# A change to a kernel

A Trainium2 kernel in raw Bass. Each change is traced through the code before it is run; then its result is given, and at the end why.

## The inputs

From the reference program:

~~~python
kernel_name = 'mk_adaln_attn_ffn_d1_seqx_r8_a3d344'
~~~

The reference program's inputs, by name, type and shape:

~~~text
x: float32 [4, 256, 256]
fside_BxSxS_0: float32 [4, 256, 256]
cond_512: float32 [4, 64]
L0_cond_w: float32 [256]
L0_cond_u: float32 [256]
L0_attn_in_proj_w: float32 [256, 1160]
L0_attn_conv_weight: float32 [4, 512]
L0_attn_conv_bias: float32 [512]
L0_attn_A_log: float32 [8]
L0_attn_dt_bias: float32 [8]
L0_attn_D_param: float32 [8]
L0_attn_norm_scale: float32 [512]
L0_attn_out_proj_w: float32 [512, 256]
L0_cond2_w: float32 [256]
L0_cond2_u: float32 [256]
L0_ffn_w1: float32 [1024, 256]
L0_ffn_b1: float32 [1024]
L0_ffn_ln_g: float32 [1024]
L0_ffn_ln_b: float32 [1024]
L0_ffn_w2: float32 [256, 1024]
L0_ffn_b2: float32 [256]
~~~

## The kernel

This version passes the check below. Parts that the changes do not touch are left out, as marked.

~~~python
from contextlib import ExitStack
import numpy as np
import concourse.bass as bass
from concourse import mybir
F32 = mybir.dt.float32
BF16 = mybir.dt.bfloat16
ALU = mybir.AluOpType
ACT = mybir.ActivationFunctionType
AX_X = mybir.AxisListType.X
P = 128
ROUND = 12582912.0
EXP_CAP = 30.0
DEN_FLOOR = 1e-8
SCALE_FLOOR = 1e-5
EPS = 1e-5
# ... lines 16 to 43 stand in the diff
        def sem(name):
            return ctx.enter_context(nc.semaphore(name))
        banks = ctx.enter_context(nc.psum_tensor("banks", [P, 8, 512], F32))
        X = [banks[:, 0, :], banks[:, 1, :]]
        TB = banks[:, 2, :]
        SB = banks[:, 3, :]
        LB = [banks[:, 4, :], banks[:, 5, :]]
        LL = banks[:, 4:6, :]
        OB = [SB, TB]
        def decay_banks(b, c):
            return banks[:, 0:2, :] if b == B - 1 and c == 1 else LL
        def h_bank(i, g):
            return TB if i < 2 else X[g] if i % 2 == 0 else LB[g]
        YB = [banks[:, 6, :], banks[:, 7, :]]
        YT = [YB[1], SB]
        ident = sb("ident", [P, P])
        ones = sb("ones", [P, P])
# ... lines 61 to 70 stand in the diff
        fdec = sb("fdec", [P, B])
        fout = sb("fout", [P, B])
        rfout = sb("rfout", [P, B])
        ew = sb("ew", [P, 2 * CT])
        eew = sb("eew", [P, 2 * CT])
        decay = sb("decay", [P, 2, CT, B])
        heads = sb("heads", [P, 3, NH])
        expa = sb("expa", [P, NH])
# ... lines 79 to 86 stand in the diff
        w1T = sb("w1T", [P, CT, NI], BF16)
        w2T = sb("w2T", [P, IT, C], BF16)
# ... lines 89 to 100 stand in the diff
        Gs = sb("Gs", [P, 2, 2, CT * T])
        th = sb("th", [P, CT * T])
        RT = sb("RT", [P, 2, CT * T])
        uT = sb("uT", [P, 2, CT, T])
        R2 = sb("R2", [P, 3, TT, C])
        bce = sb("bce", [NS, 2 * T])
        bcf = sb("bcf", [NS, 2, 2 * T])
# ... lines 108 to 119 left out
        cv = sb("cv", [P, FT, T])
        vv = sb("vv", [P, 2, TT, DI])
        dv = sb("dv", [P, TT, DI])
        vs = sb("vs", [P, DI])
        zs = sb("zs", [P, 2, TT, DI])
        dec = sb("dec", [P, TT, NH, P])
        scm = sb("scm", [P, TT, P])
        st = sb("st", [NS, DI])
        yy = sb("yy", [P, TT, DI])
# ... lines 129 to 145 left out
        q1T = sb("q1T", [P, CT, B * T], BF16)
        Ef = E[:].rearrange("p b w k t -> p (b w k t)").rearrange("p (n i f) -> p n i f", n=3, i=2)
        U, G, Y = Ef[:, 0], Ef[:, 1], Ef[:, 2]
        def y_row(i):
            return Y[:, i % 3] if i % 3 < 2 else Fs[:].rearrange("p w k t -> p (w k t)")[:, 0:NI]
        TH = wn[:, 1, 0:NI]
        Q2 = wn[:, 0].rearrange("p (i f) -> p i f", i=2)
# ... lines 153 to 166 left out
        q2T = yzT[:].rearrange("p c f t -> p (c f t)").bitcast(BF16).rearrange("p (i k t) -> p i k t", i=2, k=IT)
        ot = sb("ot", [P, 2, C])
# ... lines 169 to 194 stand in the diff
        dts = sem("dts")
        dte_ok, la_ok = sem("dte_ok"), sem("la_ok")
# ... lines 197 to 212 left out
        hq_ok, q1_ok, q1_ps, q1T_ok = sem("hq_ok"), sem("q1_ok"), sem("q1_ps"), sem("q1T_ok")
# ... lines 214 to 222 left out
        LAST = B - 1
        def halves(bank):
# ... lines 225 to 263 stand in the diff
                load(out[i // TT, (i % TT) * P:(i % TT + 1) * P, :], ot[:, i % 2], out_st[i % 2])
            for i in range(2):
                sp.wait_ge(out_st[i], 16 * (NT // 2))
        @block.gpsimd
        def _(pool):
# ... lines 269 to 282 left out
            def times_v(b, w0, w1):
                pool.wait_ge(ek_ok, b + 1)
                if b >= 2:
# ... lines 286 to 292 stand in the diff
                pool.wait_ge(ev_ok, 2 * b + 2)
                pool.tensor_tensor(Fs[:, w], Fs[:, w], E[:, b % 2, 1 + w], ALU.add).then_inc(fe_ok, 1)
# ... lines 295 to 298 left out
            def second_ratio(b):
                pool.wait_ge(num_ok, b + 1)
                pool.wait_ge(recs_ok, b + 1)
                if b >= 1:
                    pool.wait_ge(r2_ps, b)
                pool.tensor_tensor(RT[:, 1], Fs[:, 1, 1], Gs[:, 1, 0], ALU.mult).then_inc(rat2_ok, 1)
            def log_decays(b, c):
# ... lines 306 to 308 left out
                pool.tensor_tensor(dec[:, c], tri[:].unsqueeze(1).broadcast_to([P, NH, P]),
                                   la[:, b % 2, c, :].unsqueeze(2).broadcast_to([P, NH, P]), ALU.mult)\
                    .then_inc(lt_ok, 1)
            def skip_term(b, c):
# ... lines 313 to 318 left out
                pool.tensor_tensor(by_head(dv[:, c]), by_head(vv[:, b % 2, c]),
                                   heads[:, 2, :].unsqueeze(2).broadcast_to([P, NH, HD]), ALU.mult).then_inc(dv_ok, 1)
# ... lines 321 to 324 left out
            def state_values(b):
# ... lines 326 to 329 left out
                pool.tensor_tensor(by_head(vs[:]), by_head(vv[:, b % 2, 0]),
                                   grow[:, 0, :].unsqueeze(2).broadcast_to([P, NH, HD]), ALU.mult).then_inc(vs_ok, 1)
            def rsqrt(mv, r, n, src, mid, done, k, scale, eps):
                pool.tensor_scalar(mv, src, scale, eps, ALU.mult, ALU.add).then_inc(mid, 1)
# ... lines 334 to 344 left out
            def quantise_h(b):
                pool.wait_ge(hq_ok, b + 1)
                pool.wait_ge(hss_ok, b + 1)
                for c in range(TT):
                    last = pool.tensor_scalar(h0[:, c], h0[:, c], hq[:, c:c + 1], ROUND, ALU.mult, ALU.add)
                last.then_inc(q1_ok, 1)
            def residual_bias(b):
                if b == 0:
                    pool.wait_ge(b2_in, 16)
                pool.wait_ge(x2_ok, b + 1)
                pool.tensor_tensor(xb2[:, TT * b:TT * b + TT, :], x2[:],
                                   b2b[:].unsqueeze(1).broadcast_to([P, TT, C]), ALU.add).then_inc(xb2_ok, 1)
# ... lines 357 to 391 left out
            for b in range(-1, B):
                now, proj, wkv = b >= 0, b + 1 <= LAST, b + 2 <= LAST
                if b >= 1:
                    norm_h(b - 1)
                if now and wkv:
# ... lines 397 to 399 left out
                if wkv:
# ... lines 401 to 404 left out
                if wkv:
# ... lines 406 to 414 left out
                if b == LAST:
                    ffn_bias(0)
# ... lines 417 to 425 stand in the diff
                    if b == -1:
                        log_decays(b + 1, 0)
# ... lines 428 to 437 left out
                if wkv:
# ... lines 439 to 441 left out
            ffn_step(3)
            for k in range(4, NT + 4):
# ... lines 444 to 459 stand in the diff
            def make_D(b):
                act.wait_ge(gs_ok, 2 * b)
                for w in range(2):
                    for ct in range(CT):
                        dst = D[:, w, 0:2 * CT * T].rearrange("p (k c t) -> p k c t", k=2, c=CT)[:, :, ct, :]
# ... lines 465 to 474 stand in the diff
                    act.wait_ge(h0_ok, b - 2)
                act.activation(R2[:, b % 3].rearrange("p a c -> p (a c)"), TB, ACT.Copy).then_inc(r2_ok, 1)
            def features(b):
# ... lines 478 to 481 left out
                act.activation(bce[:], X[0][0:NS, :], ACT.Exp).then_inc(bce_ok, 1)
# ... lines 483 to 486 left out
                act.activation(bcf[:, b % 2], X[0][0:NS, :], ACT.Identity, bias=1.0).then_inc(bcx_ok, 1)
                act.wait_ge(sm_ps, b + 1)
                act.activation(bte[:], X[1][:, TT * NH:TT * NH + NS], ACT.Exp).then_inc(bte_ok, 1)
                act.activation(sm[:, b % 2, 0:TT * NH], X[1][:, 0:TT * NH], ACT.Copy)
                act.activation(sm[:, b % 2, TT * NH:], X[1][:, TT * NH:TT * NH + NS], ACT.Identity, bias=1.0)\
                    .then_inc(sm_ok, 1)
            def conv_last_tap(b, i):
# ... lines 494 to 506 stand in the diff
                act.activation(dty[:], dta[:], ACT.Exp).then_inc(dte_ok, 1)
            def silu_z(b, c):
# ... lines 509 to 512 left out
            def silu_conv(b, c):
# ... lines 514 to 518 left out
                act.activation(vv[:, b % 2, c], X[c], ACT.Silu).then_inc(vv_ok, 1)
            def growths(b):
# ... lines 521 to 524 left out
                act.activation(grow[:].rearrange("p a h -> p (a h)"), SB[:, TT * P:TT * P + 2 * NH], ACT.Exp)\
# ... lines 526 to 531 left out
            def state(b):
# ... lines 533 to 535 left out
                act.activation(st[:], YB[0][0:NS, :], ACT.Copy).then_inc(st_ok, 1)
            def square_y(b, c):
# ... lines 538 to 542 left out
                act.activation(junk[:, c * DI:(c + 1) * DI], YT[c], ACT.Square,
                               accum_out=yss[:, c:c + 1]).then_inc(yss_ok, 1)
            def turned_y(b, c):
# ... lines 546 to 548 left out
                act.activation(yzT[:, c].rearrange("p a t -> p (a t)"), YT[c], ACT.Copy).then_inc(yzT_ok, 1)
            def gate_h(b):
# ... lines 551 to 553 left out
                act.activation(h0[:], x2[:], ACT.Tanh, scale=0.5).then_inc(hth_ok, 1)
            def square_h(b):
# ... lines 556 to 559 left out
                for c in range(TT):
                    last = act.activation(junk[:, c * C:(c + 1) * C], h0[:, c], ACT.Square, accum_out=hss[:, c:c + 1])
                last.then_inc(hss_ok, 1)
# ... lines 563 to 570 stand in the diff
            act.wait_ge(dve_cst, 2)
# ... lines 572 to 578 stand in the diff
            act.wait_ge(w2_in, 16)
# ... lines 580 to 599 stand in the diff
                    act.wait_ge(S_ok, i)
                act.activation(TH, U[:, i % 2], ACT.Tanh, scale=0.5).then_inc(TH_ok, 1)
            def ffn_gelu(i):
# ... lines 603 to 605 left out
                act.activation(G[:, i % 2], U[:, i % 2], ACT.Gelu, scale=0.5, accum_out=gsum[:, i:i + 1])\
                    .then_inc(G_ok, 1)
            def ffn_var(i):
# ... lines 609 to 611 left out
                act.activation(junk2[:], G[:, i % 2], ACT.Square, bias=nmu[:, i:i + 1], accum_out=gvar[:, i:i + 1])\
                    .then_inc(gvar_ok, 1)
            def ffn_scale(i):
                act.wait_ge(Wg_ok, i + 1)
                act.wait_ge(grs_ok, i + 1)
                act.activation(y_row(i), y_row(i), ACT.Copy, scale=grs[:, i:i + 1]).then_inc(Yr_ok, 1)
# ... lines 618 to 621 left out
            def ffn_turned(i, g):
# ... lines 623 to 625 left out
                act.activation(q2T[:, i % 2, 4 * g:4 * g + 4, :].rearrange("p a t -> p (a t)"), YB[g],
                               ACT.Identity, bias=-ROUND).then_inc(q2T_ok, 1)
# ... lines 628 to 648 left out
            for b in range(-1, B):
                now, proj, wkv = b >= 0, b + 1 <= LAST, b + 2 <= LAST
# ... lines 651 to 675 left out
                if b >= 1:
                    turned_q1(b - 1)
# ... lines 678 to 685 stand in the diff
                    ffn_tanh(2)
                if b == LAST - 1:
# ... lines 688 to 692 left out
                    turned_y(b, 1)
                if b == LAST:
# ... lines 695 to 701 stand in the diff
                    growths(b + 1)
                    decays(b + 1, 0)
# ... lines 704 to 719 left out
        def _(dve):
            dve.memset(mhalf[:], -0.5)
            dve.memset(ones[:], 1.0)
            dve.memset(D[:, :, 2 * CT * T:], 0.0)
# ... lines 724 to 736 stand in the diff
                        last = dve.tensor_scalar(E[:, b % 2, 1 + w, 0, ct * T:(ct + 1) * T],
                                                 vT[:, b % 2, ct * T:(ct + 1) * T], cols[:, r:r + 1], EXP_CAP,
                                                 ALU.add, ALU.min)
                last.then_inc(kmin_ok, 1)
            L = 2 * CT * T
            def flat(ap):
                return ap.rearrange("p k t -> p (k t)")
            def scans(b, w):
                e = flat(E[:, b % 2, 0])
                if w == 0:
                    dve.wait_ge(ev_ok, 2 * b + 1)
# ... lines 748 to 778 left out
            def ratio(b):
                dve.wait_ge(recs_ok, b + 1)
                if b >= 1:
                    dve.wait_ge(u_ok, b)
                dve.scalar_tensor_tensor(RT[:, 0], Fs[:, 0, 1], fout[:, b:b + 1], Gs[:, 0, 0], ALU.mult,
                                         ALU.mult).then_inc(rat_ok, 1)
            def gated(b):
                dve.wait_ge(th_ok, b + 1)
                dve.wait_ge(rat_ok, b + 1)
                if b >= 2:
# ... lines 789 to 795 stand in the diff
            dve.tensor_scalar(fdec[:], ctanh[:], 0.25, 0.75, ALU.mult, ALU.add).then_inc(dve_cst, 1)
            dve.wait_ge(ew_ok, 2)
            dve.wait_ge(dve_cst, 3)
            for w in range(2):
                for ct in range(CT):
                    last = dve.tensor_scalar(decay[:, w, ct, :], fdec[:], eew[:, w * CT + ct:w * CT + ct + 1], None,
                                             ALU.mult)
            last.then_inc(dec_ok, 1)
            dve.wait_ge(dec_ok, 1)
            dve.wait_ge(mask_ok, 1)
            for w in range(2):
                for ct in range(CT):
                    dst = D[:, w, 0:L].rearrange("p (k c t) -> p k c t", k=2, c=CT)[:, :, ct, :]
                    last = dve.tensor_scalar(dst, starts[:], decay[:, w, ct, 0:1], None, ALU.mult)
            last.then_inc(D_ok, 1)
            scans(0, 0)
            dve.reciprocal(rfout[:], fout[:])
            scans(0, 1)
# ... lines 814 to 821 stand in the diff
                .then_inc(wmean_ok, 1)
            dve.wait_ge(wmean_ok, 1)
            dve.reciprocal(wrec[:], wmean[:]).then_inc(wmean_ok, 1)
# ... lines 825 to 829 left out
            def clip_weights(i):
                dve.wait_ge(wrnd_ok, i + 1)
                dve.tensor_scalar(wn[:, i], wn[:, i], ROUND + 1.0, ROUND - 1.0, ALU.min, ALU.max).then_inc(wclip_ok, 1)
# ... lines 833 to 841 left out
            def conv_taps(b, i):
                dve.wait_ge(cv0_ok, 2 * b + i + 1)
                for n in range(2 * PAD):
                    back, j = n // 2 + 1, n % 2
                    ft = 2 * i + j
# ... lines 847 to 853 stand in the diff
                bias = heads[:, 1, :].unsqueeze(1).broadcast_to([P, TT, NH])
                logit = sm[:, b % 2, 0:TT * NH].rearrange("p (a h) -> p a h", a=TT)
# ... lines 856 to 862 stand in the diff
                        dve.wait_ge(dts, DT_STEPS * b + k)
                    if k == 2:
# ... lines 865 to 867 left out
                    if k == 0:
                        ins = dve.tensor_tensor(dtx[:], logit, bias, ALU.add)
# ... lines 870 to 893 left out
            def mask_scores(b):
                dve.wait_ge(sc_ps, b + 1)
                dve.wait_ge(grow_ok, b + 1)
                dve.tensor_tensor(scm[:], SB[:, 0:TT * P].rearrange("p (c s) -> p c s", c=TT),
                                  tri[:].unsqueeze(1).broadcast_to([P, TT, P]), ALU.mult).then_inc(scm_ok, 1)
            def attend(b, c):
                dve.wait_ge(scm_ok, b + 1)
                dve.wait_ge(dex_ok, TT * b + c + 1)
                dve.tensor_tensor(dec[:, c], dec[:, c], scm[:, c].unsqueeze(1).broadcast_to([P, NH, P]), ALU.mult)\
                    .then_inc(att_ok, 1)
            def y_scale(b):
# ... lines 905 to 907 left out
                dve.tensor_tensor(by_head(yy[:, 1]), by_head(YB[0]), grow[:, 1, :].unsqueeze(2).broadcast_to(
                    [P, NH, HD]), ALU.mult).then_inc(ty_ok, 1)
            def norm_gate(b, c):
# ... lines 911 to 916 left out
                dve.scalar_tensor_tensor(yy[:, c], YT[c], yr[:, c:c + 1], zs[:, b % 2, c],
                                         ALU.mult, ALU.mult)\
# ... lines 919 to 924 stand in the diff
                dve.tensor_tensor(x2[:], halves(YB[0]), xn[:, b], ALU.add).then_inc(x2_ok, 1)
            def ffn_in(b):
                dve.wait_ge(hth_ok, b + 1)
                dve.wait_ge(r2_ok, b + 1)
# ... lines 929 to 957 left out
            def ffn_mean(i):
                dve.wait_ge(G_ok, i + 1)
                dve.tensor_scalar(nmu[:, i:i + 1], gsum[:, i:i + 1], -1.0 / NI, None, ALU.mult).then_inc(nmu_ok, 1)
# ... lines 961 to 995 left out
            def ffn_out(i):
                dve.wait_ge(fo_ps, i + 1)
                dve.wait_ge(xb2_ok, B)
# ... lines 999 to 1024 left out
            for b in range(-1, B):
                now, proj, wkv = b >= 0, b + 1 <= LAST, b + 2 <= LAST
# ... lines 1027 to 1082 left out
                if wkv:
# ... lines 1084 to 1091 left out
                if wkv:
# ... lines 1093 to 1104 left out
        def _(pe):
            def turn(dst, src, n=P):
                return pe.transpose(dst, src, ident[0:n, 0:n])
            def mm(dst, lhsT, rhs, start, stop):
                return pe.matmul(dst, lhsT, rhs, start=start, stop=stop)
            def turn_4(dst, srcs):
# ... lines 1111 to 1134 stand in the diff
                    .then_inc(q1_ps, 1)
            def features(b):
                u = uT[:, b % 2]
                pe.wait_ge(u_ok, b + 1)
                if b >= 1:
                    pe.wait_ge(vv_ok, TT * b)
                for i, f in enumerate((B0, C0)):
                    for k in range(CT):
                        last = mm(X[0][0:NS, i * T:(i + 1) * T], inw[:, k, f:f + NS], u[:, k, :], k == 0, k == CT - 1)
                last.then_inc(bc_ps, 1)
                for c in range(TT):
                    for k in range(CT):
                        mm(X[1][:, c * NH:(c + 1) * NH], u[:, k, c * P:(c + 1) * P], inw[:, k, DT0:DT0 + NH], k == 0,
                           k == CT - 1)
                for k in range(CT):
                    last = mm(X[1][:, TT * NH:TT * NH + NS], u[:, k, 0:P], inw[:, k, B0:B0 + NS], k == 0, k == CT - 1)
                last.then_inc(sm_ps, 1)
            def conv_in(b):
                for i in range(2):
# ... lines 1154 to 1159 left out
                    for j in range(2):
                        for k in range(CT):
                            f = X0 + (2 * i + j) * P
                            last = mm(X[i][:, j * T:(j + 1) * T], inw[:, k, f:f + P], uT[:, b % 2, k, :], k == 0,
                                      k == CT - 1)
                    last.then_inc(xp_ps, 1)
            def gate_in(b):
                for c in range(TT):
                    if b >= 1:
                        pe.wait_ge(dex_ok, TT * b)
                    for k in range(CT):
                        last = mm(LB[c], uT[:, b % 2, k, c * P:(c + 1) * P], inw[:, k, Z0:Z0 + DI], k == 0,
                                  k == CT - 1)
                    last.then_inc(z_ps, 1)
            def conv_turns(b):
                pe.wait_ge(tap_ok, 4 * PAD * (b + 1))
                for c in range(TT):
                    turn_4(X[c], [cv[:, ft, c * P:(c + 1) * P] for ft in range(FT)]).then_inc(cvT_ps, 1)
            def scores(b):
                pe.wait_ge(bcf_ok, b + 1)
# ... lines 1180 to 1187 stand in the diff
                mm(SB[:, TT * P:TT * P + NH], late[:], la[:, b % 2, 0, :], True, True)
                mm(SB[:, TT * P + NH:TT * P + 2 * NH], tri[:], la[:, b % 2, 1, :], True, True).then_inc(sc_ps, 1)
            def log_decays(b, c):
# ... lines 1191 to 1197 left out
                for g in range(NH // HG):
                    heads_g = dec[:, c, g * HG:(g + 1) * HG, :].rearrange("p h s -> p (h s)")
                    last = mm(decay_banks(b, c)[:, g], late[:], heads_g, True, True)
                last.then_inc(ll_ps, 1)
            def within(b, c):
                dst = YT[c]
# ... lines 1204 to 1212 left out
                if c == 0:
                    mm(dst, ident[:], dv[:, 0], True, False)
                for h in range(NH):
                    last = mm(dst[:, h * HD:(h + 1) * HD], dec[:, c, h, :], vv[:, b % 2, c, h * HD:(h + 1) * HD],
                              c == 1 and h == 0, c == 0 and h == NH - 1)
                if c == 1:
                    pe.wait_ge(skip_ok, b + 1)
                    last = mm(dst, ident[:], yy[:, 1], False, True)
                last.then_inc(y_ps, 1)
            def state(b):
# ... lines 1223 to 1226 left out
                mm(YB[0][0:NS, :], sm[:, b % 2, TT * NH:], vs[:], True, True).then_inc(st_ps, 1)
            def between(b):
                pe.wait_ge(st_ok, b + 1)
                mm(YB[0], bcf[:, b % 2, T + P:T + 2 * P], st[:], True, True).then_inc(yi_ps, 1)
            def y_turns(b, c):
                pe.wait_ge(yz_ok, TT * b + c + 1)
                turn_4(YT[c], [yy[:, c, ft * P:(ft + 1) * P] for ft in range(FT)]).then_inc(yzT_ps, 1)
            def project(b):
# ... lines 1235 to 1237 left out
                for c in range(TT):
                    pe.wait_ge(yzT_ok, TT * b + c + 1)
                    for ft in range(FT):
                        last = mm(YB[0][:, c * C:(c + 1) * C], yzT[:, c, ft, :], outw[:, ft, :], ft == 0,
# ... lines 1242 to 1278 stand in the diff
                        pe.wait_ge(q1T_ok, i + 1)
                elif i < 4:
                    pe.wait_ge(dex_ok, TT * B)
                else:
                    pe.wait_ge(U_ok, 2 * (i - 1))
                for k in range(CT):
                    last = mm(h_bank(i, g), q1T[:, k, i * P:(i + 1) * P], w1T[:, k, g * 512:(g + 1) * 512], k == 0,
                              k == CT - 1)
                last.then_inc(h_ps, 1)
            def ffn_turns(i):
                pe.wait_ge(Q2_ok, i + 1)
                for g in range(2):
                    if i >= 1:
                        pe.wait_ge(q2T_ok, 2 * (i - 1) + g + 1)
                    else:
                        pe.wait_ge(x2_ok, B)
                    turn_4(YB[g], [Q2[:, i % 2, (4 * g + k) * P:(4 * g + k + 1) * P] for k in range(4)])\
                        .then_inc(q2_ps, 1)
            def ffn_down(i):
                if i >= 2:
                    pe.wait_ge(ot_ok, i - 1)
                for k in range(IT):
                    if k % 4 == 0:
                        pe.wait_ge(q2T_ok, 2 * i + k // 4 + 1)
                    last = mm(OB[i % 2][:, 0:C], q2T[:, i % 2, k, :], w2T[:, k, :], k == 0, k == IT - 1)
                last.then_inc(fo_ps, 1)
# ... lines 1305 to 1315 left out
            for b in range(-1, B):
                now, proj, wkv = b >= 0, b + 1 <= LAST, b + 2 <= LAST
# ... lines 1318 to 1339 left out
                    y_turns(b, 0)
                if b >= 1:
# ... lines 1342 to 1358 stand in the diff
                    y_turns(b, 1)
                if b == LAST - 1:
# ... lines 1361 to 1369 stand in the diff
                    log_decays(b + 1, 1)
            ffn_step(2)
            ffn_step(3)
# ... lines 1373 to 1389 stand in the diff
    args.append(nc.dram_tensor("out_0_dram", shape, F32, kind="ExternalOutput").ap())
    build(nc, *args)
    r = run_bass_kernel_spmd(nc, [arrays], core_ids=[0])
    return r.results[0]["out_0_dram"]
~~~

## The check

Each version is built for the chip and then run in the instruction-level simulator with its race detector on. The run must end, and the outputs must be finite and agree with the reference within bounds. A version can fail by a data race, a semaphore race, a deadlock, NaN or inf, wrong values, a read of memory that it has not written, or a refusal by the build. The simulator fills memory that was never written with NaN and refuses most reads of bytes that still belong to an earlier tile.

## Change 1, to the kernel above

~~~diff
--- before.py
+++ after.py
@@ -16,28 +16,28 @@
 RMS_EPS = 1e-6
 QMAX = 127.0
 ATANH = [1.0 / (2 * k + 1) for k in range(1, 8)]
-def build(nc, x, fside, cond, wkv1_w, wkv1_u, in_w, conv_w, conv_b, a_log, dt_bias, d_param, norm_scale,
-          out_w, wkv2_w, wkv2_u, w1, b1, ln_g, ln_b, w2, b2, out):
+def build(nc, x, xT, kT, cond, prm, hprm, in_w, out_w, w1, w2, b1, ln_g, ln_b, b2, out):
     B, T, C = x.shape
     TE = cond.shape[1]
-    TAPS, DI = conv_w.shape
-    NH = a_log.shape[0]
+    NH = hprm.shape[1]
+    DI = out_w.shape[0]
     HD = DI // NH
     NS = (in_w.shape[1] - 2 * DI - NH) // 2
-    NI = w1.shape[0]
+    NI = w1.shape[2]
     CT = C // P
     TT = T // P
     FT = DI // P
     IT = NI // P
     NT = B * TT
+    TAPS = (prm.shape[1] - 4 * CT - 2 * FT) // FT
     PAD = TAPS - 1
     Z0, X0, B0, C0, DT0 = 0, DI, 2 * DI, 2 * DI + NS, 2 * DI + 2 * NS
     HG = 512 // P
     assert CT == 2 and TT == 2 and C == 256 and DI == 512 and NS == 64 and NI == 1024
     R_W1, R_W2, R_U1, R_U2 = 0, CT, 2 * CT, 3 * CT
-    NR1 = 4 * CT
-    R_NS, R_CB, R_CV = 0, FT, 2 * FT
-    NR2 = R_CV + TAPS * FT
+    R_NS = 4 * CT
+    R_CB, R_CV = R_NS + FT, R_NS + 2 * FT
+    NR = R_CV + TAPS * FT
     with ExitStack() as ctx:
         def sb(name, shape, dt=F32):
             return ctx.enter_context(nc.sbuf_tensor(name, shape, dt))
@@ -61,10 +61,7 @@
         tri = sb("tri", [P, P])
         late = sb("late", [P, P])
         starts = sb("starts", [P, CT, T])
-        rows = sb("rows", [NR1, P])
-        cols = sb("cols", [P, NR1])
-        rows2 = sb("rows2", [NR2, P])
-        cols2 = sb("cols2", [P, NR2])
+        cols = sb("cols", [P, NR])
         condb = sb("condb", [P, B, TE])
         csum = sb("csum", [P, B])
         ctanh = sb("ctanh", [P, B])
@@ -79,8 +76,6 @@
         inw = sb("inw", [P, CT, in_w.shape[1]])
         outw = sb("outw", [P, FT, C])
         wn = sb("wn", [P, 2, NI * CT])
-        w1n = wn[:, 0].rearrange("p (a c) -> p a c", a=IT)
-        w2n = wn[:, 1].rearrange("p (a c) -> p a c", a=CT)
         wabs = sb("wabs", [P, 2])
         wmean = sb("wmean", [P, 2])
         wrec = sb("wrec", [P, 2])
@@ -89,12 +84,12 @@
         lnbb = sb("lnbb", [P, NI])
         b2b = sb("b2b", [P, C])
         mhalf = sb("mhalf", [P, 2])
-        kn = sb("kn", [P, B, TT, C])
-        b1b = kn[:, 0:2].rearrange("p b a c -> p (b a c)")
-        lngb = kn[:, 2:4].rearrange("p b a c -> p (b a c)")
+        vT = sb("vT", [P, B, CT * T])
+        xcT = sb("xcT", [P, B, CT * T])
+        b1b = vT[:, 0:2].rearrange("p b f -> p (b f)")
+        lngb = xcT[:, 0:2].rearrange("p b f -> p (b f)")
         xn = sb("xn", [P, B, TT, C])
         xb2 = xn[:].rearrange("p b a c -> p (b a) c")
-        vT = sb("vT", [P, 2, CT * T])
         E = sb("E", [P, 2, 3, 2, CT * T])
         D = sb("D", [P, 2, 2 * CT * T + 1])
         Fs = sb("Fs", [P, 2, 2, CT * T])
@@ -169,26 +164,25 @@
         k_in = [sem(f"k_in{b}") for b in range(B)]
         x_in = [sem(f"x_in{b}") for b in range(B)]
         out_st = [sem(f"out_st{i}") for i in range(2)]
-        rows_in, cond_in, heads_in, rows2_in = sem("rows_in"), sem("cond_in"), sem("heads_in"), sem("rows2_in")
+        xT_in = [sem(f"xT_in{b}") for b in range(B)]
+        cols_in, cond_in, heads_in = sem("cols_in"), sem("cond_in"), sem("heads_in")
         w1_in, w2_in, inw_in, outw_in = sem("w1_in"), sem("w2_in"), sem("inw_in"), sem("outw_in")
         b2_in, ln_in = sem("b2_in"), sem("ln_in")
         c_pool = sem("c_pool")
         ident_ok = sem("ident_ok")
         mask_ok = sem("mask_ok")
         dve_cst = sem("dve_cst")
-        cols_ps, cols_ok = sem("cols_ps"), sem("cols_ok")
         ew_ok, ct_ok = sem("ew_ok"), sem("ct_ok")
         dec_ok = sem("dec_ok")
         expa_ok, outw_ok = sem("expa_ok"), sem("outw_ok")
-        cols2_ps, cols2_ok = sem("cols2_ps"), sem("cols2_ok")
         wabs_ok, wsum_ps, wmean_ok = sem("wabs_ok"), sem("wsum_ps"), sem("wmean_ok")
-        wrnd_ok, wclip_ok, wT_ps, wT_ok = sem("wrnd_ok"), sem("wclip_ok"), sem("wT_ps"), sem("wT_ok")
-        kT_ps, v_ok, kmin_ok, ek_ok = sem("kT_ps"), sem("v_ok"), sem("kmin_ok"), sem("ek_ok")
+        wrnd_ok, wclip_ok, wT_ok = sem("wrnd_ok"), sem("wclip_ok"), sem("wT_ok")
+        kmin_ok, ek_ok = sem("kmin_ok"), sem("ek_ok")
         ev_ok, D_ok = sem("ev_ok"), sem("D_ok")
         fs_ok, fe_ok, gs_ok, nd_ok = (sem(n) for n in ("fs_ok", "fe_ok", "gs_ok", "nd_ok"))
         den_ok, prod_ok, rec_ok, recs_ok = sem("den_ok"), sem("prod_ok"), sem("rec_ok"), sem("recs_ok")
         rat_ok, num_ok, rat2_ok = sem("rat_ok"), sem("num_ok"), sem("rat2_ok")
-        xT_ps, th_ok, u_ok, r2_ps, r2_ok = sem("xT_ps"), sem("th_ok"), sem("u_ok"), sem("r2_ps"), sem("r2_ok")
+        th_ok, u_ok, r2_ps, r2_ok = sem("th_ok"), sem("u_ok"), sem("r2_ps"), sem("r2_ok")
         bc_ps, sm_ps = sem("bc_ps"), sem("sm_ps")
         bce_ok, bcx_ok, sm_ok, bte_ok = sem("bce_ok"), sem("bcx_ok"), sem("sm_ok"), sem("bte_ok")
         bcf_ok, btf_ok = sem("bcf_ok"), sem("btf_ok")
@@ -225,39 +219,36 @@
             return bank.rearrange("p (a n) -> p a n", a=2)
         def by_head(ap):
             return ap.rearrange("p (h d) -> p h d", h=NH)
-        W_BANKS = [YB[0], YB[1], SB]
-        W_TURNS = 8
         block = ctx.enter_context(nc.Block())
         @block.sync
         def _(sp):
             def load(dst, src, done):
                 sp.dma_start(dst, src).then_inc(done, 16)
             def load_k(b):
-                load(kn[:, b], fside[b].rearrange("(a p) c -> p a c", p=P), k_in[b])
+                load(vT[:, b], kT[b].rearrange("p c t -> p (c t)"), k_in[b])
+            def load_xT(b):
+                load(xcT[:, b], xT[b].rearrange("p c t -> p (c t)"), xT_in[b])
             def load_x(b):
                 load(xn[:, b], x[b].rearrange("(a p) c -> p a c", p=P), x_in[b])
-            load(rows[R_W1:R_W1 + CT, :], wkv1_w.rearrange("(a p) -> a p", p=P), rows_in)
             load_k(0)
-            load(rows[R_U1:R_U1 + CT, :], wkv1_u.rearrange("(a p) -> a p", p=P), rows_in)
-            load(w1n, w1.rearrange("(a p) c -> p a c", p=P), w1_in)
-            load(w2n, w2.rearrange("(a p) c -> p a c", p=P), w2_in)
+            load_xT(0)
+            load(inw[:], in_w.rearrange("(a p) c -> p a c", p=P), inw_in)
             load_k(1)
-            load(inw[:], in_w.rearrange("(a p) c -> p a c", p=P), inw_in)
-            load_x(1)
-            for i, v in enumerate((a_log, dt_bias, d_param)):
-                load(heads[:, i, :], v.unsqueeze(0).broadcast_to([P, NH]), heads_in)
-            load(rows2[R_NS:R_NS + FT, :], norm_scale.rearrange("(a p) -> a p", p=P), rows2_in)
-            load(rows2[R_CB:R_CB + FT, :], conv_b.rearrange("(a p) -> a p", p=P), rows2_in)
-            load(rows2[R_CV:R_CV + TAPS * FT, :], conv_w.rearrange("j (a p) -> (j a) p", p=P), rows2_in)
+            load(wn[:, 0], w1.rearrange("p a n -> p (a n)"), w1_in)
+            load(wn[:, 1], w2.rearrange("p a n -> p (a n)"), w2_in)
+            load_xT(1)
             load(outw[:], out_w.rearrange("(a p) c -> p a c", p=P), outw_in)
-            load(b2b[:], b2.unsqueeze(0).broadcast_to([P, C]), b2_in)
             for b in range(2, B):
                 load_k(b)
+                load_xT(b)
+            for b in range(B):
                 load_x(b)
+            load(b2b[:], b2.unsqueeze(0).broadcast_to([P, C]), b2_in)
             load(lnbb[:], ln_b.unsqueeze(0).broadcast_to([P, NI]), ln_in)
-            sp.wait_ge(kT_ps, 2)
+            sp.wait_ge(ev_ok, 4)
+            sp.wait_ge(kmin_ok, 2)
             load(b1b, b1.unsqueeze(0).broadcast_to([P, NI]), ln_in)
-            sp.wait_ge(kT_ps, 4)
+            sp.wait_ge(th_ok, 2)
             load(lngb, ln_g.unsqueeze(0).broadcast_to([P, NI]), ln_in)
             for i in range(NT):
                 sp.wait_ge(ot_ok, i + 1)
@@ -286,7 +277,7 @@
                     pool.wait_ge(gs_ok, 2 * (b - 1))
                 Eb = E[:, b % 2]
                 pool.tensor_tensor(Eb[:, w0:w1, 1, :], Eb[:, w0:w1, 0, :],
-                                   vT[:, b % 2].unsqueeze(1).broadcast_to([P, w1 - w0, CT * T]), ALU.mult)\
+                                   vT[:, b].unsqueeze(1).broadcast_to([P, w1 - w0, CT * T]), ALU.mult)\
                     .then_inc(ev_ok, 1)
             def add_own(b, w):
                 pool.wait_ge(fs_ok, 2 * b + w + 1)
@@ -417,9 +408,9 @@
                 if b == -1:
                     pool.wait_ge(mask_ok, 3)
                     pool.wait_ge(outw_in, 16)
-                    pool.wait_ge(cols2_ok, 1)
+                    pool.wait_ge(cols_in, 16)
                     for ft in range(FT):
-                        last = pool.tensor_scalar(outw[:, ft, :], outw[:, ft, :], cols2[:, R_NS + ft:R_NS + ft + 1],
+                        last = pool.tensor_scalar(outw[:, ft, :], outw[:, ft, :], cols[:, R_NS + ft:R_NS + ft + 1],
                                                   1.0, ALU.mult, ALU.mult)
                     last.then_inc(outw_ok, 1)
                 if proj:
@@ -444,16 +435,9 @@
                 ffn_step(k)
         @block.scalar
         def _(act):
-            for w, v in ((R_W2, wkv2_w), (R_U2, wkv2_u)):
-                act.dma_start(rows[w:w + CT, :], v.rearrange("(a p) -> a p", p=P)).then_inc(rows_in, 16)
+            act.dma_start(cols[:], prm).then_inc(cols_in, 16)
             act.dma_start(condb[:], cond.unsqueeze(0).broadcast_to([P, B, TE])).then_inc(cond_in, 16)
-            act.dma_start(xn[:, 0], x[0].rearrange("(a p) c -> p a c", p=P)).then_inc(x_in[0], 16)
-            def wkv_v(b):
-                act.wait_ge(kT_ps, b + 1)
-                if b >= 2:
-                    act.wait_ge(ev_ok, 2 * (b - 1))
-                    act.wait_ge(kmin_ok, b - 1)
-                act.activation(vT[:, b % 2], TB, ACT.Copy).then_inc(v_ok, 1)
+            act.dma_start(heads[:], hprm.unsqueeze(0).broadcast_to([P, 3, NH])).then_inc(heads_in, 16)
             def wkv_exp(b):
                 act.wait_ge(kmin_ok, b + 1)
                 act.activation(E[:, b % 2, :, 0, :], E[:, b % 2, :, 0, :], ACT.Exp).then_inc(ek_ok, 1)
@@ -465,10 +449,10 @@
                         last = act.activation(dst, starts[:], ACT.Copy, scale=decay[:, w, ct, b:b + 1])
                 last.then_inc(D_ok, 1)
             def gate_x(b):
-                act.wait_ge(xT_ps, b + 1)
+                act.wait_ge(xT_in[b], 16)
                 if b >= 1:
                     act.wait_ge(u_ok, b)
-                act.activation(th[:], TB, ACT.Tanh, scale=0.5).then_inc(th_ok, 1)
+                act.activation(th[:], xcT[:, b], ACT.Tanh, scale=0.5).then_inc(th_ok, 1)
             def ratio2(b):
                 act.wait_ge(r2_ps, b + 1)
                 if b >= 3:
@@ -494,13 +478,11 @@
                 act.wait_ge(xp_ps, 2 * b + i + 1)
                 if b >= 1:
                     act.wait_ge(cvT_ps, TT * b)
-                else:
-                    act.wait_ge(cols2_ok, 1)
                 for j in range(2):
                     ft = 2 * i + j
                     w, cb = R_CV + (TAPS - 1) * FT + ft, R_CB + ft
                     last = act.activation(cv[:, ft, :], X[i][:, j * T:(j + 1) * T], ACT.Identity,
-                                          bias=cols2[:, cb:cb + 1], scale=cols2[:, w:w + 1])
+                                          bias=cols[:, cb:cb + 1], scale=cols[:, w:w + 1])
                 last.then_inc(cv0_ok, 1)
             def softplus_exp(b):
                 act.wait_ge(dts, DT_STEPS * b + 2)
@@ -563,8 +545,7 @@
             def turned_q1(b):
                 act.wait_ge(q1_ps, b + 1)
                 act.activation(q1T[:, :, b * T:(b + 1) * T], halves(TB), ACT.Identity, bias=-ROUND).then_inc(q1T_ok, 1)
-            wkv_v(0)
-            act.wait_ge(cols_ok, 1)
+            act.wait_ge(cols_in, 16)
             act.activation(ew[:], cols[:, 0:2 * CT], ACT.Exp).then_inc(ew_ok, 1)
             act.wait_ge(ew_ok, 1)
             act.activation(eew[:], ew[:], ACT.Exp, scale=-1.0).then_inc(ew_ok, 1)
@@ -572,7 +553,6 @@
             act.activation(ctanh[:], csum[:], ACT.Tanh, scale=0.5).then_inc(ct_ok, 1)
             wkv_exp(0)
             gate_x(0)
-            wkv_v(1)
             spare = dec[:].rearrange("p c h s -> p (c h s)")
             act.wait_ge(w1_in, 16)
             act.activation(spare, wn[:, 0], ACT.Abs, accum_out=wabs[:, 0:1]).then_inc(wabs_ok, 1)
@@ -580,20 +560,17 @@
             act.wait_ge(wabs_ok, 1)
             act.activation(spare, wn[:, 1], ACT.Abs, accum_out=wabs[:, 1:2]).then_inc(wabs_ok, 1)
             make_D(1)
-            act.wait_ge(heads_in, 48)
+            act.wait_ge(heads_in, 16)
             act.activation(expa[:], heads[:, 0, :], ACT.Exp).then_inc(expa_ok, 1)
             act.wait_ge(wmean_ok, 2)
             for i in range(2):
                 act.activation(wn[:, i], wn[:, i], ACT.Identity, bias=ROUND, scale=wrec[:, i:i + 1])\
                     .then_inc(wrnd_ok, 1)
             wkv_exp(1)
-            def weight_turned(g):
-                act.wait_ge(wT_ps, g + 1)
-                if g < 4:
-                    dst = w1T[:, g // 2, (g % 2) * 512:(g % 2 + 1) * 512]
-                else:
-                    dst = w2T[:, 2 * (g - 4):2 * (g - 4) + 2, :].rearrange("p a c -> p (a c)")
-                act.activation(dst, W_BANKS[g % len(W_BANKS)], ACT.Identity, bias=-ROUND).then_inc(wT_ok, 1)
+            def weight_done(i):
+                act.wait_ge(wclip_ok, i + 1)
+                dst = (w1T, w2T)[i][:].rearrange("p a n -> p (a n)")
+                act.activation(dst, wn[:, i], ACT.Identity, bias=-ROUND).then_inc(wT_ok, 1)
             def ffn_tanh(i):
                 act.wait_ge(U_ok, 2 * (i + 1))
                 if i >= 1:
@@ -678,8 +655,8 @@
                 if wkv:
                     gate_x(b + 2)
                 if b == -1:
-                    for g in range(W_TURNS):
-                        weight_turned(g)
+                    weight_done(0)
+                    weight_done(1)
                 if b == LAST - 1:
                     ffn_gelu(0)
                 if b == LAST:
@@ -695,7 +672,6 @@
                     ffn_step(2)
                 if b + 3 <= LAST:
                     make_D(b + 3)
-                    wkv_v(b + 3)
                 if proj:
                     silu_conv(b + 1, 0)
                     silu_conv(b + 1, 1)
@@ -724,13 +700,11 @@
             dve.memset(Gs[:, :, 1, CT * T - 1:], 0.0).then_inc(dve_cst, 1)
             dve.wait_ge(cond_in, 16)
             dve.reduce_sum(csum[:], condb[:], AX_X).then_inc(dve_cst, 1)
-            dve.wait_ge(cols_ps, 1)
-            dve.tensor_copy(cols[:], X[0][:, 0:NR1]).then_inc(cols_ok, 1)
             def wkv_min(b):
-                dve.wait_ge(v_ok, b + 1)
+                dve.wait_ge(k_in[b], 16)
                 if b >= 2:
                     dve.wait_ge(fe_ok, 2 * (b - 1))
-                dve.tensor_scalar(E[:, b % 2, 0, 0, :], vT[:, b % 2], EXP_CAP, None, ALU.min)
+                dve.tensor_scalar(E[:, b % 2, 0, 0, :], vT[:, b], EXP_CAP, None, ALU.min)
                 for w in range(2):
                     for ct in range(CT):
                         r = R_U1 + w * CT + ct
@@ -789,7 +763,7 @@
                     dve.wait_ge(z_ps, 2 * (b - 1))
                 dve.scalar_tensor_tensor(uT[:, b % 2].rearrange("p c t -> p (c t)"), th[:], 1.0, RT[:, 0], ALU.add,
                                          ALU.mult).then_inc(u_ok, 1)
-            dve.wait_ge(cols_ok, 1)
+            dve.wait_ge(cols_in, 16)
             wkv_min(0)
             dve.wait_ge(ct_ok, 1)
             dve.tensor_scalar(fout[:], ctanh[:], 0.05, 0.45, ALU.mult, ALU.add)
@@ -814,8 +788,6 @@
             sums(0, 0)
             sums(0, 1)
             floor_den(0)
-            dve.wait_ge(cols2_ps, 1)
-            dve.tensor_copy(cols2[:], X[1][:, 0:NR2]).then_inc(cols2_ok, 1)
             den_product(0)
             dve.wait_ge(wsum_ps, 1)
             dve.tensor_scalar(wmean[:], SB[:, 0:2], 1.0 / (NI * C), SCALE_FLOOR, ALU.mult, ALU.max)\
@@ -847,7 +819,7 @@
                     w = R_CV + (PAD - back) * FT + ft
                     if n >= 2:
                         dve.wait_ge(tap_ok, 2 * PAD * (2 * b + i) + n - 1)
-                    dve.scalar_tensor_tensor(cv[:, ft, back:], X[i][:, j * T:(j + 1) * T - back], cols2[:, w:w + 1],
+                    dve.scalar_tensor_tensor(cv[:, ft, back:], X[i][:, j * T:(j + 1) * T - back], cols[:, w:w + 1],
                                              cv[:, ft, back:], ALU.mult, ALU.add).then_inc(tap_ok, 1)
             def softplus(b, first, end):
                 by_head_2 = expa[:].unsqueeze(1).broadcast_to([P, TT, NH])
@@ -856,7 +828,7 @@
                 for k in range(first, end):
                     if k == 0:
                         if b == 0:
-                            dve.wait_ge(heads_in, 48)
+                            dve.wait_ge(heads_in, 16)
                             dve.wait_ge(expa_ok, 1)
                         dve.wait_ge(sm_ok, b + 1)
                     else:
@@ -919,6 +891,7 @@
                     .then_inc(yz_ok, 1)
             def residual(b):
                 dve.wait_ge(o_ps, b + 1)
+                dve.wait_ge(x_in[b], 16)
                 if b >= 1:
                     dve.wait_ge(xb2_ok, b)
                     dve.wait_ge(hth_ok, b)
@@ -1111,24 +1084,15 @@
                 for i, src in enumerate(srcs):
                     last = turn(dst[:, i * P:(i + 1) * P], src)
                 return last
-            def k_turns(b):
-                pe.wait_ge(k_in[b], 16)
-                turn_4(TB, [kn[:, b, a, ct * P:(ct + 1) * P] for ct in range(CT) for a in range(TT)])\
-                    .then_inc(kT_ps, 1)
-            def x_turns(b):
-                pe.wait_ge(x_in[b], 16)
-                pe.wait_ge(v_ok, b + 1)
-                turn_4(TB, [xn[:, b, a, ct * P:(ct + 1) * P] for ct in range(CT) for a in range(TT)])\
-                    .then_inc(xT_ps, 1)
             def r2_turns(b):
                 pe.wait_ge(rat2_ok, b + 1)
-                pe.wait_ge(th_ok, b + 1)
-                pe.wait_ge(v_ok, min(b + 2, B))
+                if b >= 2:
+                    pe.wait_ge(q1T_ok, b - 1)
                 turn_4(TB, [RT[:, 1, ct * T + a * P:ct * T + (a + 1) * P] for a in range(TT) for ct in range(CT)])\
                     .then_inc(r2_ps, 1)
             def q1_turns(b):
                 pe.wait_ge(q1_ok, b + 1)
-                pe.wait_ge(r2_ok, min(b + 3, B))
+                pe.wait_ge(r2_ok, min(b + 2, B))
                 if b >= LAST - 2:
                     pe.wait_ge(U_ok, 2 if b == LAST - 2 else 4)
                 turn_4(TB, [h0[:, c, ct * P:(ct + 1) * P] for ct in range(CT) for c in range(TT)])\
@@ -1180,8 +1144,6 @@
                 pe.wait_ge(la_ok, b + 1)
                 if b >= 1:
                     pe.wait_ge(yzT_ok, TT * b)
-                else:
-                    pe.wait_ge(wT_ok, W_TURNS)
                 for c in range(TT):
                     mm(SB[:, c * P:(c + 1) * P], bcf[:, b % 2, c * P:(c + 1) * P],
                        bcf[:, b % 2, T + c * P:T + (c + 1) * P], True, True)
@@ -1242,37 +1204,15 @@
                                   ft == FT - 1)
                 last.then_inc(o_ps, 1)
             pe.wait_ge(ident_ok, 1)
-            k_turns(0)
-            pe.wait_ge(rows_in, 16 * 4)
-            turn(X[0][:, 0:NR1], rows[:], NR1).then_inc(cols_ps, 1)
-            x_turns(0)
-            pe.wait_ge(th_ok, 1)
-            k_turns(1)
-            pe.wait_ge(rows2_in, 16 * 3)
-            turn(X[1][:, 0:NR2], rows2[:], NR2).then_inc(cols2_ps, 1)
             pe.wait_ge(wabs_ok, 2)
             pe.wait_ge(dve_cst, 1)
             mm(SB[:, 0:2], ones[:], wabs[:], True, True).then_inc(wsum_ps, 1)
-            def weight_turns(g):
-                if g % 4 == 0:
-                    pe.wait_ge(wclip_ok, g // 4 + 1)
-                if g == 2:
-                    pe.wait_ge(wmean_ok, 1)
-                if g >= len(W_BANKS):
-                    pe.wait_ge(wT_ok, g - len(W_BANKS) + 1)
-                if g < 4:
-                    srcs = [w1n[:, (g % 2) * 4 + k, (g // 2) * P:(g // 2 + 1) * P] for k in range(4)]
-                else:
-                    srcs = [w2n[:, k % 2, (2 * (g - 4) + k // 2) * P:(2 * (g - 4) + k // 2 + 1) * P]
-                            for k in range(4)]
-                turn_4(W_BANKS[g % len(W_BANKS)], srcs).then_inc(wT_ps, 1)
             pe.wait_ge(inw_in, 16)
-            pe.wait_ge(cols_ok, 1)
-            pe.wait_ge(cols2_ok, 1)
             def ffn_up(i, g):
                 pe.wait_ge(q1T_ok, i // TT + 1)
                 if i < 2:
                     if i == 0 and g == 0:
+                        pe.wait_ge(wT_ok, 2)
                         pe.wait_ge(r2_ok, B)
                     else:
                         pe.wait_ge(U_ok, 2 * i + g)
@@ -1342,17 +1282,8 @@
                     q1_turns(b - 1)
                 if b == LAST - 1:
                     ffn_up(1, 0)
-                if wkv:
-                    if b >= 1:
-                        pe.wait_ge(q1T_ok, b)
-                    else:
-                        pe.wait_ge(r2_ok, b + 2)
-                    x_turns(b + 2)
                 if proj:
                     gate_in(b + 1)
-                if b == -1:
-                    for g in range(W_TURNS):
-                        weight_turns(g)
                 if proj:
                     conv_turns(b + 1)
                 if now:
@@ -1361,9 +1292,6 @@
                     ffn_up(1, 1)
                 if now:
                     project(b)
-                if b + 3 <= LAST:
-                    pe.wait_ge(th_ok, b + 3)
-                    k_turns(b + 3)
                 if proj:
                     scores(b + 1)
                     log_decays(b + 1, 0)
@@ -1373,17 +1301,32 @@
             q1_turns(LAST)
             for k in range(4, NT + 3):
                 ffn_step(k)
-_INS = ['x', 'fside_BxSxS_0', 'cond_512', 'L0_cond_w', 'L0_cond_u', 'L0_attn_in_proj_w', 'L0_attn_conv_weight',
-        'L0_attn_conv_bias', 'L0_attn_A_log', 'L0_attn_dt_bias', 'L0_attn_D_param', 'L0_attn_norm_scale',
-        'L0_attn_out_proj_w', 'L0_cond2_w', 'L0_cond2_u', 'L0_ffn_w1', 'L0_ffn_b1', 'L0_ffn_ln_g', 'L0_ffn_ln_b',
-        'L0_ffn_w2', 'L0_ffn_b2']
+def lay_out(inputs):
+    def by_channel(a):
+        b, t, c = a.shape
+        return a.transpose(0, 2, 1).reshape(b, c // P, P, t).transpose(0, 2, 1, 3)
+    def weight(w):
+        n, c = w.shape
+        return w.T.reshape(c // P, P, n).transpose(1, 0, 2)
+    def columns(v):
+        return v.reshape(-1, P).T
+    g = {name: np.asarray(inputs[name]) for name in inputs}
+    order = [("x", g['x']), ("xT", by_channel(g['x'])), ("kT", by_channel(g['fside_BxSxS_0'])),
+             ("cond", g['cond_512']),
+             ("cols", np.concatenate([columns(g[n]) for n in (
+                 'L0_cond_w', 'L0_cond2_w', 'L0_cond_u', 'L0_cond2_u', 'L0_attn_norm_scale',
+                 'L0_attn_conv_bias', 'L0_attn_conv_weight')], axis=1)),
+             ("heads", np.stack([g['L0_attn_A_log'], g['L0_attn_dt_bias'], g['L0_attn_D_param']])),
+             ("in_w", g['L0_attn_in_proj_w']), ("out_w", g['L0_attn_out_proj_w']),
+             ("w1", weight(g['L0_ffn_w1'])), ("w2", weight(g['L0_ffn_w2'])), ("b1", g['L0_ffn_b1']),
+             ("ln_g", g['L0_ffn_ln_g']), ("ln_b", g['L0_ffn_ln_b']), ("b2", g['L0_ffn_b2'])]
+    return [(name, np.ascontiguousarray(a)) for name, a in order]
 def kernel(**inputs):
     import concourse.bacc as bacc
     from concourse.bass_utils import run_bass_kernel_spmd
     nc = bacc.Bacc("TRN2", target_bir_lowering=False, num_devices=1)
     arrays, args = {}, []
-    for name in _INS:
-        a = np.ascontiguousarray(inputs[name])
+    for name, a in lay_out(inputs):
         arrays[f"in_{name}_dram"] = a
         args.append(nc.dram_tensor(f"in_{name}_dram", a.shape, mybir.dt.from_np(a.dtype), kind="ExternalInput").ap())
     shape = inputs['x'].shape
~~~

### Trace

1. Hunks in order.
- Signature and constants: new arguments `xT, kT, prm, hprm`; `NI = w1.shape[2]`, one column table of `NR`, TAPS derived.
- Buffers: `rows`, `cols`, `rows2`, `cols2` become one `cols`; `w1n`, `w2n`, `kn` go; `vT` becomes [P, B, 512]; `xcT` is new; `b1b` and `lngb` now alias slots 0:2 of `vT` and `xcT`.
- Semaphores: `xT_in`, `cols_in` added; `kT_ps`, `v_ok`, `xT_ps`, `cols*_ps/ok`, `wT_ps` removed.
- SP loads: reordered, with new guards before `b1b` and `lngb`.
- Pool: `vT[:, b]`, and `cols` for the out-projection scale.
- ACT: loads `cols`, `condb`, `heads`; `wkv_v` gone; `gate_x` reads `xcT`; `weight_done` replaces eight evacuations.
- DVE: waits on `k_in[b]`, `cols_in`, `heads_in` 16; `residual` waits on `x_in[b]`.
- PE: k, x, row and weight turns removed; waits of `r2_turns` and `q1_turns` altered; `scores` loses the `wT_ok` wait; `ffn_up(0,0)` gains `wT_ok` 2.
- Host: `lay_out`.

2. Do host layouts match the old contents? `by_channel` gives [b, P, CT, T], flattened to ct*T + t. The old turns wrote ct outer and a inner, which is the same order. `columns` concatenates cond_w, cond2_w, cond_u, cond2_u, matching R_W1=0, R_W2=CT, R_U1=2CT, R_U2=3CT. Norm, conv bias and conv weight follow at 4CT, R_CB, R_CV, with conv rows in order j*FT+a. The argument order of `build` equals the list order. Consistent.

3. Weights: w1 becomes [P, CT, NI], 2*1024 = 2048 per partition, and `w1T[:, k, n]` reads it so. w2 becomes [P, IT, C], 8*256 = 2048, matching `w2T`. The scale sum covers all elements in any order. `weight_done` waits `wclip_ok` i+1, a condition the old PE turns also imposed before the evacuations at this place. `ffn_up(0,0)` waits `wT_ok` 2, and that is both increments. `TH` overlays `wn[:, 1]`; its write waits `U_ok`, behind h matmuls, which are behind `wT_ok` 2. Ordered.

4. `b1b` over `vT[:, 0:2]`: readers are DVE (`kmin_ok` 2) and Pool multiplications (`ev_ok`, two per block, 4 covers blocks 0 and 1). SP waits both. `lngb` over `xcT[:, 0:2]`: the only printed reader is `gate_x`, and `th_ok` 2 closes it. The first loads landed before those reads through `k_in` and `xT_in`.

5. `heads_in`: one DMA gives 16; ACT and DVE wait 16. Pool's use sits behind hidden waits in lines 313 to 318, which cannot be judged. `cols_in` reaches 16 once; ACT waits for it before `ew`, so the later conv bias reads on ACT are covered. DVE waits before `wkv_min(0)`, which covers the taps.

6. `xn[:, b]` is now read by `residual` after `x_in[b]` 16; the overlaying `xb2` write follows `x2_ok`. Closed.

7. TB now has fewer users: `r2_turns`, `q1_turns`, `ffn_up` for i < 2, and OB. With k and x turns gone, which waits guarded the rest? The old `x_turns(b+2)` came after `q1T_ok` b, so it also shielded the next block's `r2_turns`. The new `r2_turns(b)` waits `q1T_ok` b-1 for b >= 2, and the new `q1_turns(b)` waits `r2_ok` min(b+2, B). Do these agree with PE program order?

8. The call of `r2_turns` is in a hidden line, but its place can be bounded. The printed part of the PE loop from `q1_turns(b - 1)` to its end, diff hunks included, holds no `r2_turns`. The diff does not move a call either. B is at least 4, since the old SP waited `kT_ps` 4 and used `kn[:, 2:4]`.

9. In the passing version, iteration 1 runs `q1_turns(0)`, which waits `r2_ok` min(3, B) = 3. ACT raises `r2_ok` once per `ratio2(b)`, and each waits `r2_ps` b+1. Count 3 therefore needs `r2_turns(0)`, `(1)` and `(2)`. PE's sequencer would stand at that wait, so all three must precede `q1_turns(0)` on PE, otherwise the old kernel would hang. The old `pe.wait_ge(r2_ok, b + 2)` in iteration 0 asks for 2, which fits `r2_turns(b + 1)` in iteration b.

10. New version, same order. Iteration -1: `r2_turns(0)` has no q1 wait. Iteration 0: `r2_turns(1)` has none, since b < 2. Then `r2_turns(2)` comes before `q1_turns(0)`, with b = 2: `pe.wait_ge(q1T_ok, 1)`. Who raises `q1T_ok` to 1? `turned_q1(0)` on ACT, after `act.wait_ge(q1_ps, 1)`. `q1_ps` is raised by `q1_turns(0)`, which lies later in PE's own stream. PE waits for itself.

11. Could another increment meet it? The printed increments of `q1_ps` and `q1T_ok` are only those in `q1_turns` and `turned_q1`. The printed calls of `q1_turns` are `if b >= 1: q1_turns(b - 1)` and the final `q1_turns(LAST)`. An earlier hidden call of block 0 is excluded by the old ordering: it too would have needed `r2_ok` 3. So the cycle holds on every schedule.

12. The looser `q1_turns` wait is a second question: `q1_turns(0)` would name only `r2_ok` 2 while `r2_turns(2)` has just filled TB for ACT. It would be a TB overwrite against `ratio2(2)`, unless another wait on PE covers that read. It cannot be reached, because PE stops before it.

13. Space: `kn` and the two-slot `vT` took 2B+4 KiB, and `vT` plus `xcT` take 4B KiB. The growth is moderate and the total cannot be formed from the printed lines. The new operands are legal SBUF DMA and ACT/DVE forms.

14. Ranking: layouts, aliases and weight path hold. The certain fault is the wait of `r2_turns(2)` on `q1T_ok` 1, placed ahead of the turns that produce it. A TB race behind it, if there is one, is masked. The forecast is a deadlock, with PE stuck in iteration 1 and the other engines starved after it.

Verdict before the run: it deadlocks (chance of passing: 4 in 100).

### Result

The version failed with a data race.

~~~text
RaceCondition: Single-core race (core 0)
READ(vT) without proper synchronization with prior op WRITE(vT) that updates ln_in to 32, but this READ only waited on ln_in >= 0. The prior op is SDMA packets on HWDGE queue of SP (qSPDynamicHW) engines 0,1,2,3,4,5,6,7,8,9,10,11,12,13,14,15 (#18 on engine 0).
Prior Instruction I-72 :  SP DMACopy wait:S[kmin_ok]>=2 out=[dt.float32@vT_set:[[2048, 128], [1, 1024]]] in=[dt.float32@in_b1_dram_set:[[0, 128], [1, 1024]]] queue=qSPDynamicHW mode=Copy oob_is_err=True cce_op=AluOpType.bypass single_packet=False ant_dge_precooked=True  update:S[ln_in]+=16
Current Instruction I-1085 : DVE TensorScalarPtr out=[dt.float32@E_set+1024:[[6144, 128], [1, 256]]] in=[dt.float32@vT_set:[[2048, 128], [1, 256]], dt.float32@cols_set+4:[[32, 128], [1, 1]], 30] op0=AluOpType.add reverse0=False op1=AluOpType.min reverse1=False apply_transpose=False is_tensor_scalar_addr=False is_scalar_tensor_tensor=False is_tensor_tensor_scan=False negate_second_output=False 
~~~

## Trying a fix

The DVE `tensor_scalar` I-1085 reads `vT` from element 0 and writes `E_set+1024`, which is `E[:, 0, 1, 0]`; `cols_set+4` is `R_U1`. It is `wkv_min` at an even block after 0, so block 2. Its line still says `vT[:, b % 2, ...]`, although the change made `vT` one slot per block. It reads block 0's slot, where SP's `b1` load I-72 (`ln_in` to 32) lands after `kmin_ok` 2. A repair must index `b`; a wait would only order wrong data. Hidden behind it, steps 9 and 10 hold: `r2_turns(2)` precedes `q1_turns(0)` on PE yet waits for its `q1T_ok` 1. The order of these turns on TB is r2(0), r2(1), r2(2), q1(0), r2(3), q1(1), so `r2_turns(b)` needs `q1T_ok` b-2 from block 3, `r2_ok` b before, and `q1_turns` needs `r2_ok` b+3.

~~~diff
--- before.py
+++ after.py
@@ -710,5 +710,5 @@
                         r = R_U1 + w * CT + ct
                         last = dve.tensor_scalar(E[:, b % 2, 1 + w, 0, ct * T:(ct + 1) * T],
-                                                 vT[:, b % 2, ct * T:(ct + 1) * T], cols[:, r:r + 1], EXP_CAP,
+                                                 vT[:, b, ct * T:(ct + 1) * T], cols[:, r:r + 1], EXP_CAP,
                                                  ALU.add, ALU.min)
                 last.then_inc(kmin_ok, 1)
@@ -1087,11 +1087,13 @@
             def r2_turns(b):
                 pe.wait_ge(rat2_ok, b + 1)
-                if b >= 2:
-                    pe.wait_ge(q1T_ok, b - 1)
+                if b >= 3:
+                    pe.wait_ge(q1T_ok, b - 2)
+                elif b >= 1:
+                    pe.wait_ge(r2_ok, b)
                 turn_4(TB, [RT[:, 1, ct * T + a * P:ct * T + (a + 1) * P] for a in range(TT) for ct in range(CT)])\
                     .then_inc(r2_ps, 1)
             def q1_turns(b):
                 pe.wait_ge(q1_ok, b + 1)
-                pe.wait_ge(r2_ok, min(b + 2, B))
+                pe.wait_ge(r2_ok, min(b + 3, B))
                 if b >= LAST - 2:
                     pe.wait_ge(U_ok, 2 if b == LAST - 2 else 4)
~~~

Every printed `vT` read then uses its own block's slot, and `kmin_ok` 2 with `ev_ok` 4 closes the slots that `b1b` takes. Each write to TB waits for the previous ACT read, and no PE wait depends on a later turn. The remaining risk is in left-out lines: a Pool wait on `heads_in` 48 would hang, or a stale slot index or a guard lost with the removed turns could show. The printed paths look closed, so a pass is likely. Chance of passing: 84 in 100.

The patched version passed the check.

The run confirms the three edits together, in the simulator and not on a chip. None was tested alone, and no run showed the deadlock. The patch cures both faults and gives up nothing of the change. "Each write to TB waits for the previous ACT read" is loosely put for one case: `q1_turns(3)` itself names no `q1T_ok` 3; that wait stands earlier on PE, in `ffn_up`, and ACT's order behind `hss_ok` gives the same order. The `heads_in` risk was a guess at left-out lines.

## Why change 1 failed

By the code's reuse of `vT`, the last read of a slot must come before its overwrite. Before the change `b1b` lay over `kn`, read by PE's turns alone and closed by `kT_ps` 2, while `vT` lay elsewhere. The second rule: a wait may not count an increment that needs a later instruction of its own queue. A chip would be harmed: DVE and the DMA are unordered, and even a lucky order gives block 2 wrong keys.

The trace in hindsight. Step 4 went wrong. It said "SP waits both" and took `kmin_ok` 2 to end all DVE reads of slots 0 and 1, assuming that each used the slot of its own block. Step 1 likewise recorded the DVE hunk without the inner read. The hunk ends one line before it, at `r = R_U1 + w * CT + ct`, and the read stands unchanged in the kernel's listing, with `vT[:, b % 2, ...]`.

Steps 9 and 10 hold on the printed code: the old `r2_ok` 3 puts `r2_turns(2)` before `q1_turns(0)`, so the wait on `q1T_ok` 1 closes a cycle. No run reached it, since the race was met first. Step 14 was wrong to forecast the deadlock as the failure, and wrong to say that the aliases hold: the alias `b1b` over `vT[:, 0:2]` is the one that failed. The patched version also restores `min(b + 3, B)`, which settles step 12's question.

Step 10 also passed `r2_turns(1)` without asking who had emptied TB. Before the change, `pe.wait_ge(r2_ok, b + 2)` ahead of `x_turns(b + 2)` asked for 1 in iteration -1, and the old `r2_turns(1)` came after that turn, since it waited for `th_ok` 2. That wait was removed with the turns, and the patched version names `r2_ok` b for blocks 1 and 2. No run shows whether a left-out wait would have ordered `r2_turns(1)` without it.

To carry over. When a buffer goes from two rotating slots to one per block, list every textual read of it, in unchanged lines too, and evaluate the index at the first block past the old rotation. Where slots are reused as well, check after that that the overwrite is ordered behind the last reader of each slot.
